# A change to a kernel

A Trainium2 kernel in raw Bass. Each change is traced through the code before it is run; then its result is given, and at the end why.

## The inputs

The reference program's inputs, by name, type and shape:

~~~text
x: float32 [12500, 16]
src: int32 [412500]
dst: int32 [412500]
edge_attr_8: float32 [412500, 8]
edge_weight: float32 [412500]
L0_gnn_W1: float32 [32, 16]
L0_gnn_b1: float32 [32]
L0_gnn_W2: float32 [16, 32]
L0_gnn_b2: float32 [16]
L1_gnn_node_enc_w0: float32 [16, 64]
L1_gnn_node_enc_b0: float32 [64]
L1_gnn_node_enc_w1: float32 [64, 64]
L1_gnn_node_enc_b1: float32 [64]
L1_gnn_node_enc_g: float32 [64]
L1_gnn_node_enc_beta: float32 [64]
L1_gnn_edge_enc_w0: float32 [8, 64]
L1_gnn_edge_enc_b0: float32 [64]
L1_gnn_edge_enc_w1: float32 [64, 64]
L1_gnn_edge_enc_b1: float32 [64]
L1_gnn_edge_enc_g: float32 [64]
L1_gnn_edge_enc_beta: float32 [64]
L1_gnn_edge_blk_w0: float32 [2, 192, 64]
L1_gnn_edge_blk_b0: float32 [2, 64]
L1_gnn_edge_blk_w1: float32 [2, 64, 64]
L1_gnn_edge_blk_b1: float32 [2, 64]
L1_gnn_edge_blk_g: float32 [2, 64]
L1_gnn_edge_blk_beta: float32 [2, 64]
L1_gnn_node_blk_w0: float32 [2, 128, 64]
L1_gnn_node_blk_b0: float32 [2, 64]
L1_gnn_node_blk_w1: float32 [2, 64, 64]
L1_gnn_node_blk_b1: float32 [2, 64]
L1_gnn_node_blk_g: float32 [2, 64]
L1_gnn_node_blk_beta: float32 [2, 64]
L1_gnn_dec_w0: float32 [64, 64]
L1_gnn_dec_b0: float32 [64]
L1_gnn_dec_w1: float32 [64, 16]
L1_gnn_dec_b1: float32 [16]
~~~

## The kernel

This version passes the check below. Parts that the changes do not touch are left out, as marked.

~~~python
import concourse.bass as bass
from concourse import mybir
from contextlib import ExitStack
F32, I32, BF16 = mybir.dt.float32, mybir.dt.int32, mybir.dt.bfloat16
ACT = mybir.ActivationFunctionType
ALU = mybir.AluOpType
AX = mybir.AxisListType
N = 12500
E = 412500
C = 98
NP = 128 * C
G = 8
NIT = 404
# ... lines 14 to 19 stand in the diff
TILE_SLOT = [SLOT_TILE.index(t) for t in range(G)]
ENGINES = ("tensor", "vector", "scalar", "gpsimd", "sync")
def in_block(nc, progs):
    with nc.Block() as block:
        for e, go in progs.items():
            {"tensor": block.tensor, "vector": block.vector, "scalar": block.scalar,
             "gpsimd": block.gpsimd, "sync": block.sync}[e](go)
class Flow:
    def __init__(self, nc, kept):
        self.nc, self.kept = nc, kept
        self.q = {e: [] for e in ENGINES}
    def count(self, name, by):
        sem, n = self.kept[name] if name in self.kept else (self.kept["ctx"].enter_context(self.nc.semaphore(f"f_{name}")), 0)
        self.kept[name] = (sem, n + by)
        return self.kept[name]
    def op(self, e, fn, *toks):
        tok = self.count(e, 1)
        self.q[e].append((toks, fn, tok[0], 1))
        return tok
    def dma(self, e, name, fn, *toks):
        tok = self.count("d_" + name, 16)
        self.q[e].append((toks, fn, tok[0], 16))
        return tok
    def wait(self, e, *toks):
        self.q[e].append((toks, None, None, 0))
    def emit(self, e, eng):
        seen = {}
        for toks, fn, sem, inc in self.q[e]:
# ... lines 48 to 53 left out
    def run(self, warm):
        def prog(e):
            def go(eng):
                if e == "scalar":
                    warm(eng)
                self.emit(e, eng)
            return go
        in_block(self.nc, {e: prog(e) for e in ENGINES if self.q[e]})
def bc(ap, shape):
    return ap.to_broadcast(shape)
def build(nc, a, out):
    ctx = ExitStack()
    with ctx:
        def sbuf(c, name, shape, dt=F32):
            return c.enter_context(nc.sbuf_tensor(name, shape, dt))
        def dram(name, shape, dt=F32):
            return nc.dram_tensor(name, shape, dt, kind="Internal").ap()
# ... lines 71 to 77 stand in the diff
        same_d = dram("same_d", (NT,))
        chain_d = dram("chain_d", (NT,))
        xs_d = dram("xs_d", (NP, 16))
        ys_d = dram("ys_d", (NP, 16))
# ... lines 82 to 84 left out
        z_d = dram("z_d", (NIT, 128, 512))
        r_d = dram("r_d", (NIT, 128, 512))
        ps = [ctx.enter_context(nc.psum_tensor(f"ps{i}", [128, 512], F32)) for i in range(6)]
        psw = ctx.enter_context(nc.psum_tensor("psw", [128, 1024], F32))
        ident = sbuf(ctx, "ident", [128, 128])
        iow = sbuf(ctx, "iow", [128, 128])
# ... lines 91 to 93 left out
        dlT = sbuf(ctx, "dlT", [128, NT])
        gidx = sbuf(ctx, "gidx", [128, C], I32)
        lidx = sbuf(ctx, "lidx", [128, NB], I32)
        basei = sbuf(ctx, "basei", [1, NT], I32)
        xf = sbuf(ctx, "xf", [128, C, 16])
        dis = sbuf(ctx, "dis", [128, C])
        cnt = sbuf(ctx, "cnt", [128, C])
        e_w1 = [sbuf(ctx, f"e_w1_{i}", [128, 128]) for i in range(3)]
        e_b1 = [sbuf(ctx, f"e_b1_{i}", [3, 512], BF16) for i in range(3)]
# ... lines 103 to 115 left out
        e_g = [sbuf(ctx, f"e_g{i}", [128, 64]) for i in range(3)]
        e_be = [sbuf(ctx, f"e_be{i}", [128, 64]) for i in range(3)]
        d_w0 = sbuf(ctx, "d_w0", [64, 64])
        d_w1 = sbuf(ctx, "d_w1", [64, 16])
        d_b1 = sbuf(ctx, "d_b1", [1, 16])
        g_w1 = sbuf(ctx, "g_w1", [16, 32])
# ... lines 122 to 127 stand in the diff
            eng.tensor_scalar(t.bitcast(I32), v.bitcast(I32), 1, None, ALU.arith_shift_right)
            eng.drain()
            eng.tensor_scalar(y.bitcast(I32), t.bitcast(I32), -1.0, MAGIC, ALU.mult, ALU.add)
            for _ in range(3):
                eng.drain()
                eng.tensor_tensor(t, y, y, ALU.mult)
                eng.drain()
                eng.scalar_tensor_tensor(out=m, in0=t, scalar=-0.5, in1=v, op0=ALU.mult, op1=ALU.mult)
                eng.drain()
                last = eng.scalar_tensor_tensor(out=y, in0=m, scalar=1.5, in1=y, op0=ALU.add, op1=ALU.mult)
# ... lines 138 to 146 stand in the diff
            t0 = f.op("gpsimd", lambda e: e.memset(ident[:, :], 0.0))
            t_id = f.op("gpsimd", lambda e: e.affine_select(
                out=ident[:, :], in_=ident[:, :], compare_op=ALU.not_equal, fill=1.0, base=0,
                pattern=[[-1, 128]], channel_multiplier=1), t0)
            iowi = sbuf(c, "iowi", [128, 128], I32)
            iopi = sbuf(c, "iopi", [128, 1], I32)
            ioti = sbuf(c, "ioti", [128, NB], I32)
            ionn = sbuf(c, "ionn", [C, 128], I32)
            t1 = f.op("gpsimd", lambda e: e.iota(iowi[:, :], pattern=[[1, 128]], base=0, channel_multiplier=0))
# ... lines 156 to 194 stand in the diff
                                                            op0=ALU.mult, op1=ALU.add), t, t3)
            hii = sbuf(c, "hii", [128, NB], I32)
# ... lines 197 to 204 stand in the diff
            tt = f.op("vector", lambda e: e.tensor_copy(lof[:, :], loi[:, :]), tt)
            def per(ap, n):
# ... lines 207 to 214 left out
            cum = sbuf(c, "cum", [C, 128])
# ... lines 216 to 228 left out
            tm = f.op("gpsimd", lambda e: e.affine_select(out=tri[:, :], in_=tri[:, :], compare_op=ALU.is_gt, fill=0.0,
                                                          base=0, pattern=[[1, C]], channel_multiplier=-1), tm)
# ... lines 231 to 233 left out
            tx = f.op("vector", lambda e: e.tensor_tensor_scan(gf[:, :], one2[:, :], mx[:, :], 0.0, ALU.mult, ALU.max), t)
# ... lines 235 to 239 left out
                     if C + 1 <= 128 else None, t)
            p3 = f.op("tensor", lambda e: e.matmul(ps[3][0:C, 0:1], row2[0:1, 0:C], ones[0:1, 0:1], start=True, stop=True), t)
# ... lines 242 to 247 stand in the diff
            t = f.op("vector", lambda e: e.tensor_tensor(gi[:, :], nn[:, :], cum[:, :], ALU.add), t, t6)
            t = f.dma("sync", "gi", lambda e: e.dma_start(gi_d.rearrange("(p n) -> p n", p=C), gi[:, :]), t)
# ... lines 250 to 255 stand in the diff
                return v.rearrange("(o f) -> o f", o=1)
            w1t = [sbuf(c, f"w1t{i}", [128, 64]) for i in range(6)]
# ... lines 258 to 303 left out
            load(d_b1[:, :], rowv(a["L1_gnn_dec_b1"]))
            load(g_w1[:, :], a["w1t"])
# ... lines 306 to 312 stand in the diff
                return f.op("vector", lambda e: e.tensor_copy(dst[64:128, 64:128], src[64:128, :]), tok, z)
            def parts3(name, dst, rest, W, times, tok):
                for k in range(3):
                    part = sbuf(c, f"{name}_p{k}", [1, W * times], BF16)
# ... lines 317 to 320 left out
                    if k < 2:
                        left = sbuf(c, f"{name}_r{k}", [1, W])
                        tok = f.op("vector", lambda e, left=left, rest=rest, part=part: e.tensor_tensor(
                            left[:, :], rest[:, :], part[:, 0:W], ALU.subtract), t)
                        rest = left
            for i in range(6):
                t = f.op("vector", lambda e, i=i: e.reduce_sum(mm[i][:, :], w1t[i][:, :], axis=AX.X), tw)
                t2 = f.op("vector", lambda e, i=i: e.reduce_sum(mb[i][:, :], b1t[i][:, :], axis=AX.X), tw)
                t = f.op("vector", lambda e, i=i: e.tensor_scalar(mm[i][:, :], mm[i][:, :], 1.0 / 64, None, ALU.mult), t)
                t2 = f.op("vector", lambda e, i=i: e.tensor_scalar(mb[i][:, :], mb[i][:, :], 1.0 / 64, None, ALU.mult), t2)
                if i < 3:
                    t = f.op("vector", lambda e, i=i: e.tensor_scalar(w1t[i][:, :], w1t[i][:, :], mm[i][:, 0:1], None, ALU.subtract), t)
                    t2 = f.op("vector", lambda e, i=i: e.tensor_scalar(b1t[i][:, :], b1t[i][:, :], mb[i][:, 0:1], None, ALU.subtract), t2)
                    bdiag(e_w1[i], w1t[i], t)
                    parts3(f"e{i}", e_b1[i], b1t[i], 64, 8, t2)
                else:
                    f.op("vector", lambda e, i=i: e.tensor_scalar(n_w1[i - 3][:, :], w1t[i][0:64, :], mm[i][0:64, 0:1], None, ALU.subtract), t)
                    t2 = f.op("vector", lambda e, i=i: e.tensor_scalar(b1t[i][:, :], b1t[i][:, :], mb[i][:, 0:1], None, ALU.subtract), t2)
# ... lines 339 to 348 left out
                parts3(f"b{s}", bab[s], both, 128, 4, t)
            for i, (g, s) in enumerate([(0, 0), (0, 1), (1, 1)]):
# ... lines 351 to 358 stand in the diff
            with eng.Fori(3, NIT // 4) as i:
                for b in range(4):
                    step(i * 4 + b, i, b)
            for j in range(NIT, NIT + tail):
                step(j, j // 4, j % 4)
        def stage(j, off):
            return not isinstance(j, int) or 0 <= j - off < NIT
        def done(eng, sem, j, off):
            v = j - (off - 1)
            if not isinstance(v, int) or v > 0:
                eng.wait_ge(sem, v)
# ... lines 370 to 376 left out
        iow8 = bc(iow[:, :].rearrange("p (o e) -> p o e", o=1), [128, G, 128])
        def onehot(eng, P, j):
# ... lines 379 to 417 stand in the diff
            FS = (64 if mlp else 0) + (FG if ew2 is not None else 0)
            FM = FS - FG if ew2 is not None else 64
            SP_ = 128 if FS == 80 else FS
            seg_rows = seg_d.rearrange("w t f -> w (t f)")
            with ExitStack() as c:
                def many(name, shape, dt=F32, n=2):
                    return [sbuf(c, f"{tag}_{name}{b}", shape, dt) for b in range(n)]
                def sem(name):
                    return c.enter_context(nc.semaphore(f"{tag}_{name}"))
# ... lines 427 to 430 left out
                P = many("P", [128, G, 128])
                R = many("R", [128, G, FS])
                sg = many("sg", [128, G * FS])
                s_m = sems("mark")
                s_ix, s_g, s_so = sems("ix", 4), sems("g", 4), sems("so")
                v_p, p_seg, a_seg = sem("vp"), sem("pseg"), sem("aseg")
# ... lines 437 to 455 left out
                def sp(eng):
                    def step(j, i, b):
# ... lines 458 to 484 left out
                        if stage(j, L_ST):
# ... lines 486 to 488 left out
                            eng.dma_start(seg_rows[:, bass.ds((j - L_ST) * (G * FS), G * FS)], sg[k][:, :]).then_inc(s_so[k], 16)
# ... lines 490 to 495 left out
                    for k in range(2):
                        eng.wait_ge(s_so[k], 16 * (NIT // 2))
                        if zout is not None:
                            eng.wait_ge(s_ro[k], 16 * (NIT // 2))
                def pool(eng):
                    def step(j, i, b):
                        if stage(j, L_GA):
                            k = (b - L_GA) % 4
                            landed(eng, s_ix, 1, i, b, L_GA)
                            if expand:
                                done(eng, v_add, j, L_GA + 4)
                            if ew2 is not None:
                                done(eng, v_msg, j, L_GA + 4)
                            settle(eng, s_m[1])
                            for s in range(G):
                                eng.indirect_dma_start(out=gt[k][:, s, :], out_offset=None, in_=table[:, :],
                                                       in_offset=bass.IndirectOffsetOnAxis(ap=ix[k][:, s:s + 1], axis=0),
                                                       ).then_inc(s_g[k], 16)
                    drive(eng, step, L_GA)
                def dve(eng):
                    def step(j, i, b):
                        if stage(j, L_ADD) and expand:
# ... lines 518 to 521 left out
                            eng.tensor_tensor(Gs[k][:, :], pexp[k], gt[k4][:, :, :].rearrange("p s f -> p (s f)"),
                                              ALU.add).then_inc(v_add, 1)
                        if stage(j, L_LN):
                            k, k4 = (b - L_LN) % 2, (b - L_LN) % 4
                            done(eng, p_seg, j, L_LN + 2)
                            onehot(eng, P[k], j - L_LN).then_inc(v_p, 1)
                            if ew2 is not None:
                                landed(eng, s_g, G, i, b, L_LN)
                                eng.tensor_tensor(R[k][:, :, FM:FS], gt[k4][:, :, :],
                                                  bc(ew2[:, bass.ds((j - L_LN) * G, G)].rearrange("p (s o) -> p s o", o=1),
                                                     [128, G, FG]), ALU.mult).then_inc(v_msg, 1)
                            if mlp:
# ... lines 534 to 542 left out
                                eng.tensor_tensor(R[k][:, :, 0:64], ps[2 + k][:, :].rearrange("p (s f) -> p s f", s=G),
                                                  bc(yy[:, :].rearrange("p (s o) -> p s o", o=1), [128, G, 64]),
                                                  ALU.mult).then_inc(v_ln, 1)
                    drive(eng, step, L_LN)
                def act(eng):
                    warm(eng)
                    def step(j, i, b):
                        if stage(j, L_PT) and expand:
                            landed(eng, s_dl, 1, i, b, L_PT)
                            done(eng, a_pt, j, L_PT + 1)
                            eng.activation(ab[:, :], dl[(b - L_PT) % 2][:, :], ACT.Abs, bias=iop[:, 0:1]).then_inc(a_ab, 1)
# ... lines 554 to 571 left out
                        if stage(j, L_SEG):
# ... lines 573 to 575 left out
                            eng.activation(sg[k][:, :].rearrange("p (t f) -> p t f", t=G),
                                           psw[:, 0:G * SP_].rearrange("p (t f) -> p t f", t=G)[:, :, 0:FS],
                                           ACT.Copy).then_inc(a_seg, 1)
                            if zout is not None:
                                done(eng, p_rt, j, L_SEG)
                                landed(eng, s_ro, 1, i, b, L_SEG + 2)
                                eng.activation(rT[k][:, :], ps[5][:, :], ACT.Copy).then_inc(a_rt, 1)
                    drive(eng, step, L_SEG)
                def pe(eng):
                    def step(j, i, b):
# ... lines 586 to 594 left out
                        if stage(j, L_PRE) and mlp:
# ... lines 596 to 607 left out
                            last.then_inc(p_pre, 1)
                        if stage(j, L_SEG):
# ... lines 610 to 620 left out
                            last.then_inc(p_seg, 1)
                            if zout is not None:
# ... lines 623 to 631 left out
                                last.then_inc(p_rt, 1)
                        if stage(j, L_EXP) and expand:
# ... lines 634 to 641 left out
                            last.then_inc(p_b, 1)
                    drive(eng, step, L_SEG)
                in_block(nc, {"sync": sp, "gpsimd": pool, "vector": dve, "scalar": act, "tensor": pe})
        SUM_COLS = 20
        def node_sums(f, c, tag, seg_d, FS, agg, meanwhile=None):
# ... lines 647 to 650 left out
            K = sbuf(c, f"{tag}_K", [FS, NT])
# ... lines 652 to 682 left out
        def sums_of(tag, seg_d, FS, agg):
            with ExitStack() as c:
                f = Flow(nc, kept)
                toks = node_sums(f, c, tag, seg_d, FS, agg)
                f.wait("gpsimd", *toks[SUM_COLS - 1::SUM_COLS], toks[-1])
                f.run(warm)
        def skewed(groups):
            groups, live, end = list(groups), [], object()
            while groups or live:
                live += groups[:1]
                groups = groups[1:]
                live = [g for g in live if next(g, end) is not end]
        GROUPS = [(g, min(4, C - g)) for g in range(0, C, 4)]
        def all16(ap):
            return ap[:, :, :].rearrange("p c f -> p (c f)")
        def b16(v):
            return bc(v[:, :].rearrange("p (c o) -> p c o", o=1), [128, C, 16])
        def norm16(f, x, t1, st, tok):
            t = f.op("vector", lambda e: e.reduce_sum(st[0][:, :], x[:, :, :], axis=AX.X), tok)
            t = f.op("vector", lambda e: e.tensor_scalar(st[1][:, :], st[0][:, :], 1.0 / 16, None, ALU.mult), t)
            t = f.op("vector", lambda e: e.tensor_tensor(x[:, :, :], x[:, :, :], b16(st[1]), ALU.subtract), t)
            t = f.op("vector", lambda e: e.tensor_tensor(t1[:, :, :], x[:, :, :], x[:, :, :], ALU.mult), t)
            t = f.op("vector", lambda e: e.reduce_sum(st[0][:, :], t1[:, :, :], axis=AX.X), t)
            t = f.op("vector", lambda e: e.tensor_scalar(st[1][:, :], st[0][:, :], 1.0 / 16, EPS, ALU.mult, ALU.add), t)
            t = f.op("vector", lambda e: newton(e, st[2][:, :], st[1][:, :], st[0][:, :], st[3][:, :]), t)
            return f.op("vector", lambda e: e.tensor_tensor(x[:, :, :], x[:, :, :], b16(st[2]), ALU.mult), t)
        def some(*toks):
            return [t for t in toks if t is not None]
        def transposed(f, src, g, m, K, bank, dst, src_tok, bank_free, dst_free, by="scalar"):
            for i in range(m):
                p = f.op("tensor", lambda e, i=i: e.matmul(bank[0:K, 128 * i:128 * i + 128], src(g + i), ident[:, :],
                                                           start=True, stop=True), *some(src_tok, bank_free))
# ... lines 715 to 822 stand in the diff
                w1, b1 = n_w1[stage_i], n_b1[stage_i]
                F_ = {}
                if edges is not None:
                    agg = sbuf(c, f"{tag}_agg", [128, C, 64])
# ... lines 827 to 834 left out
                def group(n, g, m):
                    k = n % 2
                    W = 128 * m
# ... lines 838 to 919 left out
                if nxt is not None:
                    f.wait("sync", F_[("AB", 0)], F_[("AB", 1)])
                if dec:
                    st = [sbuf(c, f"{tag}_st{i}", [128, C]) for i in range(4)]
                    t1 = sbuf(c, f"{tag}_t1", [128, C, 16])
# ... lines 925 to 928 left out
                    t = f.dma("sync", "out", lambda e: e.dma_start(
                        out[full * C:N, :].rearrange("(o c) f -> o (c f)", o=1),
# ... lines 931 to 936 stand in the diff
        edge_loop("s1", 64, ta_d, seg64_d, mlp=(e_w1[2], e_b1[2]), expand=True, zsrc=(z_d, r_d), zws=(zw[1], zw[2]))
        node_phase("n1", 128, lambda i: NA[:, i, :], nb_w0[1], n_b0[2], 2, True, dec=True, edges=2)
def kernel(**inputs):
# ... lines 940 to 945 left out
    def padded(x, fill):
        return _np.concatenate([x, _np.full((pad,) + x.shape[1:], fill, x.dtype)])
    def slots(x):
        x = x.reshape(NIT, 2, 4, 128).transpose(3, 0, 2, 1)
# ... lines 950 to 956 stand in the diff
    arr["dst_s"] = slots(dst)
    arr["dst_t"] = dst.reshape(NT, 128)
    base, last = dst[0::128], dst[127::128]
    arr["base_n"], arr["last_n"] = base, last
    arr["base_s"] = base.reshape(NIT, 2, 4).transpose(0, 2, 1).reshape(NT)
# ... lines 962 to 968 stand in the diff
    arr["w1t"], arr["w2t"] = v.pop("L0_gnn_W1").T, v.pop("L0_gnn_W2").T
    arr.update(v)
# ... lines 971 to 980 left out
~~~

## The check

Each version is built for the chip and then run in the instruction-level simulator with its race detector on. The run must end, and the outputs must be finite and agree with the reference within bounds. A version can fail by a data race, a semaphore race, a deadlock, NaN or inf, wrong values, a read of memory that it has not written, or a refusal by the build. The simulator fills memory that was never written with NaN and refuses most reads of bytes that still belong to an earlier tile.

## Change 1, to the kernel above

~~~diff
--- before.py
+++ after.py
@@ -14,6 +14,7 @@
 NT = NIT * G
 NB = 26
 NTL = NT - (NB - 1) * 128
+TABW = 258
 EPS = 1e-5
 MAGIC = 1597463007.0
 SLOT_TILE = [(s // 2) + 4 * (s % 2) for s in range(G)]
@@ -71,7 +72,10 @@
         kept = {"ctx": ctx}
         dl_d = dram("dl_d", (NT * 128,), BF16)
         gi_d = dram("gi_d", (NP,), I32)
-        seg4_d = dram("seg4_d", (128, NT, 4))
+        ti_d = dram("ti_d", (NP,), I32)
+        tab_d = dram("tab_d", (NT, TABW))
+        run_d = dram("run_d", (2, NT))
+        car_d = dram("car_d", (2, NT))
         seg80_d = dram("seg80_d", (128, NT, 80))
         seg16_d = dram("seg16_d", (128, NT, 16))
         seg64_d = dram("seg64_d", (128, NT, 64))
@@ -122,6 +126,9 @@
         g_b1 = sbuf(ctx, "g_b1", [32, 1])
         g_w2 = sbuf(ctx, "g_w2", [32, 16])
         g_b2 = sbuf(ctx, "g_b2", [128, 16])
+        NA = sbuf(ctx, "NA", [128, C, 128])
+        tidx = sbuf(ctx, "tidx", [128, C], I32)
+        nodei = sbuf(ctx, "nodei", [128, C], I32)
         def warm(eng):
             eng.activation(wrm[:, 1:2], wrm[:, 0:1], ACT.Silu)
         def newton(eng, y, v, t, m):
@@ -138,9 +145,6 @@
             return last
         with ExitStack() as c:
             f = Flow(nc, kept)
-            wsem = "w"
-            def load(dst, src, *toks):
-                return f.dma("sync", wsem, lambda eng: eng.dma_start(dst, src), *toks)
             f.op("vector", lambda e: e.memset(wrm[:, :], 0.5))
             f.op("vector", lambda e: e.memset(ones[:, :], 1.0))
             f.op("vector", lambda e: e.memset(ones3[:, :], 1.0))
@@ -156,39 +160,23 @@
             t2 = f.op("gpsimd", lambda e: e.iota(iopi[:, :], pattern=[[0, 1]], base=0, channel_multiplier=-1))
             t3 = f.op("gpsimd", lambda e: e.iota(ioti[:, :], pattern=[[128, NB]], base=0, channel_multiplier=1))
             t4 = f.op("gpsimd", lambda e: e.iota(ionn[:, :], pattern=[[1, 128]], base=0, channel_multiplier=128))
+            f.op("gpsimd", lambda e: e.iota(nodei[:, :], pattern=[[1, C]], base=0, channel_multiplier=C))
             t_iow = f.op("vector", lambda e: e.tensor_copy(iow[:, :], iowi[:, :]), t1)
             f.op("vector", lambda e: e.tensor_copy(iop[:, :], iopi[:, :]), t2)
-            dsl = sbuf(c, "dsl", [128, NT], I32)
-            bsl = sbuf(c, "bsl", [128, NT], I32)
-            lsl = sbuf(c, "lsl", [128, NT], I32)
-            dnat = sbuf(c, "dnat", [101, 32, 128], I32)
-            dlb = sbuf(c, "dlb", [101, 32, 128], BF16)
             bpq = sbuf(c, "bpq", [128, NB], I32)
             lpq = sbuf(c, "lpq", [128, NB], I32)
             zrow = sbuf(c, "zrow", [128, 64])
-            ld = f.dma("sync", "i0", lambda e: e.dma_start(dsl[:, :], a["dst_s"]))
-            ld = f.dma("sync", "i0", lambda e: e.dma_start(bsl[:, :], a["base_s"].partition_broadcast(128)))
-            t = f.op("vector", lambda e: e.tensor_tensor(dlT[:, :], dsl[:, :], bsl[:, :], ALU.subtract), ld)
-            ld = f.dma("sync", "i1", lambda e: e.dma_start(dnat[:, :, :], a["dst_t"].rearrange("(p q) e -> p q e", p=101)))
-            td = f.op("vector", lambda e: e.tensor_tensor(
-                dlb[:, :, :], dnat[:, :, :], bc(dnat[:, :, 0:1], [101, 32, 128]), ALU.subtract), ld)
-            f.dma("sync", "st", lambda e: e.dma_start(dl_d.rearrange("(p n) -> p n", p=101),
-                                                      dlb[:, :, :].rearrange("p q e -> p (q e)")), td)
-            ld = f.dma("sync", "i2", lambda e: e.dma_start(bsl[:, :], a["base_n"].partition_broadcast(128)), t)
-            ld = f.dma("sync", "i2", lambda e: e.dma_start(lsl[:, :], a["last_n"].partition_broadcast(128)))
-            f.op("vector", lambda e: e.tensor_scalar(basei[:, :], bsl[0:1, :], 64.0, None, ALU.mult), ld)
-            same = sbuf(c, "same", [128, NT])
-            chain = sbuf(c, "chain", [128, NT])
-            sz = f.op("vector", lambda e: e.memset(same[:, 0:1], 0.0))
-            t = f.op("vector", lambda e: e.tensor_tensor(same[:, 1:NT], bsl[:, 1:NT], lsl[:, 0:NT - 1], ALU.is_equal), ld)
-            sg = f.op("vector", lambda e: e.tensor_tensor(dsl[:, :].bitcast(F32), bsl[:, :], lsl[:, :], ALU.is_equal), ld, t)
-            cz = f.op("vector", lambda e: e.memset(chain[:, 0:1], 0.0))
-            t5 = f.op("vector", lambda e: e.tensor_tensor(chain[:, 1:NT], same[:, 1:NT],
-                                                          dsl[:, 0:NT - 1].bitcast(F32), ALU.mult), sg, t)
-            f.dma("sync", "st", lambda e: e.dma_start(same_d.rearrange("(o n) -> o n", o=1), same[0:1, :]), t, sz)
-            f.dma("sync", "st", lambda e: e.dma_start(chain_d.rearrange("(o n) -> o n", o=1), chain[0:1, :]), t5, cz)
             ld = f.dma("sync", "i3", lambda e: e.dma_start(bpq[:, :], a["base_pq"]))
             ld = f.dma("sync", "i3", lambda e: e.dma_start(lpq[:, :], a["last_pq"]))
+            room = NA[:, :, :].rearrange("p c f -> p (c f)")
+            tab = room[0:101, 0:32 * TABW].rearrange("p (q e) -> p q e", e=TABW)
+            msk = room[0:101, 32 * TABW:32 * TABW + 4096].rearrange("p (q e) -> p q e", e=128)
+            dnat, wnat = tab[:, :, 0:128].bitcast(I32), tab[:, :, 128:256]
+            bn, ln = sbuf(c, "bn", [2, NT], I32), sbuf(c, "ln", [2, NT], I32)
+            ld_d = f.dma("sync", "i1", lambda e: e.dma_start(dnat, a["dst_t"].rearrange("(p q) e -> p q e", p=101)))
+            ld_w = f.dma("sync", "i2", lambda e: e.dma_start(wnat, a["ew_t"].rearrange("(p q) e -> p q e", p=101)))
+            f.dma("sync", "i0", lambda e: e.dma_start(bn[:, :], a["base_n"].partition_broadcast(2)))
+            ld_n = f.dma("sync", "i0", lambda e: e.dma_start(ln[:, :], a["last_n"].partition_broadcast(2)))
             lf = sbuf(c, "lf", [128, NB])
             t = f.op("vector", lambda e: e.tensor_tensor(lf[:, :], lpq[:, :], bpq[:, :], ALU.subtract), ld)
             f.op("vector", lambda e: e.scalar_tensor_tensor(out=lidx[:, :], in0=lf[:, :], scalar=float(NT), in1=ioti[:, :],
@@ -197,8 +185,8 @@
             loi = sbuf(c, "loi", [128, NB], I32)
             hif = sbuf(c, "hif", [128, NB])
             lof = sbuf(c, "lof", [128, NB])
-            ohh = sbuf(c, "ohh", [128, NB, 128])
-            ohl = sbuf(c, "ohl", [128, NB, 128])
+            ohh = sbuf(c, "ohh", [128, NB, 128], BF16)
+            ohl = sbuf(c, "ohl", [128, NB, 128], BF16)
             t = f.op("vector", lambda e: e.tensor_scalar(hii[:, :], bpq[:, :], 7, None, ALU.arith_shift_right), ld)
             tt = f.op("vector", lambda e: e.tensor_scalar(loi[:, :], bpq[:, :], 127, None, ALU.bitwise_and), ld)
             t = f.op("vector", lambda e: e.tensor_copy(hif[:, :], hii[:, :]), t)
@@ -242,6 +230,10 @@
             t = f.op("vector", lambda e: e.tensor_copy(col[:, 0:1], ps[1][0:C, 0:1]), p1)
             t5 = f.op("vector", lambda e: e.tensor_copy(col[:, 1:2], ps[3][0:C, 0:1]), p3)
             t6 = f.op("vector", lambda e: e.tensor_scalar(cum[:, :], cum[:, :], col[:, 0:1], -1.0, ALU.add, ALU.add), t, p1)
+            ti = sbuf(c, "ti", [C, 128], I32)
+            t = f.op("vector", lambda e: e.tensor_copy(ti[:, :], cum[:, :]), t6)
+            t = f.dma("sync", "ti", lambda e: e.dma_start(ti_d.rearrange("(p n) -> p n", p=C), ti[:, :]), t)
+            f.dma("sync", "st", lambda e: e.dma_start(tidx[:, :], ti_d.rearrange("(p n) -> p n", p=128)), t)
             t7 = f.op("vector", lambda e: e.tensor_scalar(mx[:, :], gf[:, :], col[:, 1:2], None, ALU.max), t5, p2)
             t = f.op("vector", lambda e: e.tensor_tensor(gf[:, :], nn[:, :], mx[:, :], ALU.subtract), t7)
             t = f.op("vector", lambda e: e.tensor_scalar(nn[:, :], gf[:, :], 127.0, float(NT), ALU.min, ALU.mult), t)
@@ -250,6 +242,94 @@
             f.dma("sync", "st", lambda e: e.dma_start(gidx[:, :], gi_d.rearrange("(p n) -> p n", p=128)), t)
             t = f.op("vector", lambda e: e.memset(zrow[:, :], 0.0))
             f.dma("sync", "st", lambda e: e.dma_start(tb_d[NP:NP + 128, :], zrow[:, :]), t)
+            lastd = bc(dnat[:, :, 127:128], [101, 32, 128])
+            cn, es = sbuf(c, "cn", [101, 32]), sbuf(c, "es", [101, 32])
+            crs = sbuf(c, "crs", [101, 2, 32])
+            same, chain, runs = [sbuf(c, n, [2, NT]) for n in ("same", "chain", "runs")]
+            t = f.op("vector", lambda e: e.tensor_tensor(msk, dnat, lastd, ALU.is_equal), ld_d)
+            t1 = f.op("vector", lambda e: e.reduce_sum(cn[:, :], msk, axis=AX.X), t)
+            f.dma("sync", "rn", lambda e: e.dma_start(run_d[1, :].rearrange("(p q) -> p q", p=101), cn[:, :]), t1)
+            t = f.op("vector", lambda e: e.tensor_tensor(msk, msk, wnat, ALU.mult), t1, ld_w)
+            t = f.op("vector", lambda e: e.reduce_sum(es[:, :], msk, axis=AX.X), t)
+            tr = f.dma("sync", "rn", lambda e: e.dma_start(run_d[0, :].rearrange("(p q) -> p q", p=101), es[:, :]), t)
+            tr = f.dma("sync", "rl", lambda e: e.dma_start(runs[:, :], run_d), tr)
+            tb = f.op("vector", lambda e: e.tensor_scalar(basei[:, :], bn[0:1, :], 64.0, None, ALU.mult), ld_n)
+            sz = f.op("vector", lambda e: e.memset(same[:, 0:1], 0.0))
+            t = f.op("vector", lambda e: e.tensor_tensor(same[:, 1:NT], bn[:, 1:NT], ln[:, 0:NT - 1], ALU.is_equal), ld_n)
+            one = ln[:, :].bitcast(F32)
+            sg = f.op("vector", lambda e: e.tensor_tensor(one, bn[:, :], ln[:, :], ALU.is_equal), t, tb)
+            cz = f.op("vector", lambda e: e.memset(chain[:, 0:1], 0.0))
+            t5 = f.op("vector", lambda e: e.tensor_tensor(chain[:, 1:NT], same[:, 1:NT], one[:, 0:NT - 1], ALU.mult), sg)
+            f.dma("sync", "st", lambda e: e.dma_start(same_d.rearrange("(o n) -> o n", o=1), same[0:1, :]), t, sz)
+            f.dma("sync", "st", lambda e: e.dma_start(chain_d.rearrange("(o n) -> o n", o=1), chain[0:1, :]), t5, cz)
+            into = bn[:, :].bitcast(F32)
+            z = f.op("vector", lambda e: e.memset(into[:, 0:1], 0.0), sg)
+            t = f.op("vector", lambda e: e.tensor_tensor(into[:, 1:NT], runs[:, 0:NT - 1], same[:, 1:NT], ALU.mult), tr, t, sg)
+            t = f.op("vector", lambda e: e.tensor_tensor_scan(runs[:, :], chain[:, :], into, 0.0, ALU.mult, ALU.add), t, z, t5, cz)
+            t = f.dma("sync", "cr", lambda e: e.dma_start(car_d, runs[:, :]), t)
+            t = f.dma("sync", "cl", lambda e: e.dma_start(crs[:, :, :], car_d.rearrange("f (p q) -> p f q", p=101)), t)
+            t = f.op("vector", lambda e: e.tensor_copy(tab[:, :, 256:258], crs[:, :, :].rearrange("p f q -> p q f")), t)
+            f.dma("sync", "st", lambda e: e.dma_start(tab_d.rearrange("(p q) e -> p q e", p=101), tab), t)
+            f.wait("sync", kept["d_st"])
+            f.run(lambda eng: None)
+        cg = ctx.enter_context(ExitStack())
+        ew = sbuf(cg, "ew", [128, NT])
+        ys = sbuf(cg, "ys", [128, C, 16])
+        with ExitStack() as c:
+            f = Flow(nc, kept)
+            queues = ["sync", "scalar"]
+            def load(dst, src, *toks):
+                queues.reverse()
+                return f.dma(queues[0], "w", lambda eng: eng.dma_start(dst, src), *toks)
+            dsl = sbuf(c, "dsl", [128, NT], I32)
+            bsl = sbuf(c, "bsl", [128, NT], I32)
+            dlb = room[0:101, 32 * TABW:32 * TABW + 2048].bitcast(BF16).rearrange("p (q e) -> p q e", e=128)
+            DC = 7
+            gd = [sbuf(c, f"gd{b}", [128, DC, TABW]) for b in range(3)]
+            hit = [sbuf(c, f"hit{b}", [128, DC, 128]) for b in range(2)]
+            dsum = sbuf(c, "dsum", [128, C])
+            add2 = [sbuf(c, f"add2{b}", [128, DC, 2]) for b in range(2)]
+            dg, nt1, nt2, y = [sbuf(c, f"dg{i}", [128, C]) for i in range(4)]
+            xs = ys
+            def degrees():
+                used = [None] * 3
+                for n, lo in enumerate(range(0, C, DC)):
+                    m, k = min(DC, C - lo), n % 3
+                    for q in range(m):
+                        t = f.dma("gpsimd", f"g{k}", lambda e, k=k, q=q, lo=lo: e.indirect_dma_start(
+                            out=gd[k][:, q, :], out_offset=None, in_=tab_d,
+                            in_offset=bass.IndirectOffsetOnAxis(ap=tidx[:, lo + q:lo + q + 1], axis=0)), *([used[k]] if used[k] else []))
+                    dst, wt = gd[k][:, 0:m, 0:128].bitcast(I32), gd[k][:, 0:m, 128:256]
+                    h, ad = hit[n % 2][:, 0:m, :], add2[n % 2][:, 0:m, :]
+                    node = nodei[:, lo:lo + m].rearrange("p (c o) -> p c o", o=1)
+                    t1 = f.op("vector", lambda e, h=h, dst=dst, node=node, m=m: e.tensor_tensor(
+                        h, dst, bc(node, [128, m, 128]), ALU.is_equal), t)
+                    t2 = f.op("vector", lambda e, h=h, lo=lo, m=m: e.reduce_sum(cnt[:, lo:lo + m], h, axis=AX.X), t1)
+                    t3 = f.op("vector", lambda e, h=h, ad=ad, k=k, m=m: e.tensor_tensor(
+                        ad, gd[k][:, 0:m, 256:258], bc(h[:, :, 0:1], [128, m, 2]), ALU.mult), t1)
+                    t4 = f.op("vector", lambda e, h=h, wt=wt: e.tensor_tensor(h, h, wt, ALU.mult), t2, t3)
+                    used[k] = t4
+                    t5 = f.op("vector", lambda e, h=h, lo=lo, m=m: e.reduce_sum(dsum[:, lo:lo + m], h, axis=AX.X), t4)
+                    cv, dv = [v[:, lo:lo + m].rearrange("p (c o) -> p c o", o=1) for v in (cnt, dsum)]
+                    f.op("vector", lambda e, cv=cv, ad=ad: e.tensor_tensor(cv, cv, ad[:, :, 1:2], ALU.add), t3)
+                    t = f.op("vector", lambda e, dv=dv, ad=ad: e.tensor_tensor(dv, dv, ad[:, :, 0:1], ALU.add), t5)
+                return t
+            t_deg = degrees()
+            tw = load(xf[:, :, :], a["x"].rearrange("(p c) f -> p c f", p=128))
+            t = f.op("vector", lambda e: e.tensor_scalar(dg[:, :], dsum[:, :], 1.0, None, ALU.add), t_deg)
+            tp = f.op("vector", lambda e: e.tensor_scalar(dis[:, :], dg[:, :], 0.0, None, ALU.is_gt), t)
+            t = f.op("vector", lambda e: e.tensor_scalar(dg[:, :], dg[:, :], 1e-30, None, ALU.max), t, tp)
+            t = f.op("vector", lambda e: newton(e, y[:, :], dg[:, :], nt1[:, :], nt2[:, :]), t)
+            t = f.op("vector", lambda e: e.tensor_tensor(dis[:, :], dis[:, :], y[:, :], ALU.mult), t, tp)
+            t_xs = f.op("vector", lambda e: e.tensor_tensor(
+                xs[:, :, :], xf[:, :, :], bc(dis[:, :].rearrange("p (c o) -> p c o", o=1), [128, C, 16]), ALU.mult), t, tw)
+            ld = f.dma("sync", "i0", lambda e: e.dma_start(dsl[:, :], a["dst_s"]))
+            ld = f.dma("sync", "i0", lambda e: e.dma_start(bsl[:, :], a["base_s"].partition_broadcast(128)))
+            f.dma("sync", "st", lambda e: e.dma_start(ew[:, :], a["ew_s"]))
+            f.op("vector", lambda e: e.tensor_tensor(dlT[:, :], dsl[:, :], bsl[:, :], ALU.subtract), ld)
+            td = f.op("vector", lambda e: e.tensor_tensor(dlb, dnat, bc(dnat[:, :, 0:1], [101, 32, 128]), ALU.subtract))
+            f.dma("sync", "st", lambda e: e.dma_start(dl_d.rearrange("(p n) -> p n", p=101),
+                                                      dlb.rearrange("p q e -> p (q e)")), td)
             def colv(v):
                 return v.rearrange("(p o) -> p o", o=1)
             def rowv(v):
@@ -306,7 +386,7 @@
             load(g_b1[:, :], colv(a["L0_gnn_b1"]))
             load(g_w2[:, :], a["w2t"])
             load(g_b2[:, :], a["L0_gnn_b2"].partition_broadcast(128))
-            tw = load(xf[:, :, :], a["x"].rearrange("(p c) f -> p c f", p=128))
+            tw = kept["d_w"]
             def bdiag(dst, src, tok):
                 z = f.op("vector", lambda e: e.memset(dst[:, :], 0.0))
                 f.op("vector", lambda e: e.tensor_copy(dst[0:64, 0:64], src[0:64, :]), tok, z)
@@ -351,8 +431,10 @@
                 zt = sbuf(c, f"zt{i}", [128, 64])
                 t = f.op("vector", lambda e, g=g, s=s, zt=zt: e.tensor_scalar(zt[:, :], w0t[s][:, :], gct[g][:, 0:1], None, ALU.mult), tw)
                 bdiag(zw[i], zt, t)
+            f.dma("sync", "st", lambda e: e.dma_start(xs_d.rearrange("(p c) f -> p (c f)", p=128),
+                                                      xs[:, :, :].rearrange("p c f -> p (c f)")), t_xs)
             f.wait("sync", kept["d_st"], kept["d_w"])
-            f.run(lambda eng: None)
+            f.run(warm)
         def drive(eng, step, tail):
             for j in range(12):
                 step(j, j // 4, j % 4)
@@ -379,39 +461,6 @@
             return eng.tensor_tensor(P[:, :, :], iow8,
                                      bc(dlT[:, bass.ds(j * G, G)].rearrange("p (s o) -> p s o", o=1), [128, G, 128]),
                                      ALU.is_equal)
-        def degree_loop(ew4, segd, dlh, iowh):
-            iow8h = bc(iowh[:, :].rearrange("p (o e) -> p o e", o=1), [128, G, 128])
-            with ExitStack() as c:
-                P = [sbuf(c, f"dP{b}", [128, G, 128], BF16) for b in range(4)]
-                v_p, p_s, a_e, d_s = [c.enter_context(nc.semaphore(f"dg_{n}")) for n in ("p", "s", "e", "d")]
-                def dve(eng):
-                    def step(j, i, b):
-                        done(eng, p_s, j, 4)
-                        eng.tensor_tensor(P[b][:, :, :], iow8h,
-                                          bc(dlh[:, bass.ds(j * G, G)].rearrange("p (s o) -> p s o", o=1), [128, G, 128]),
-                                          ALU.is_equal).then_inc(v_p, 1)
-                    drive(eng, step, 0)
-                def pe(eng):
-                    def step(j, i, b):
-                        done(eng, v_p, j, 0)
-                        done(eng, a_e, j, 4)
-                        for s in range(G):
-                            t = SLOT_TILE[s]
-                            last = eng.matmul(ps[b][:, 4 * t:4 * t + 4], P[b][:, s, :],
-                                              ew4[:, bass.ds(j * G + s, 1), :].rearrange("p o f -> p (o f)"), start=True, stop=True)
-                        last.then_inc(p_s, 1)
-                    drive(eng, step, 0)
-                def act(eng):
-                    warm(eng)
-                    def step(j, i, b):
-                        done(eng, p_s, j, 0)
-                        eng.activation(segd[:, bass.ds(j * G, G), :].rearrange("p t f -> p (t f)"), ps[b][:, 0:4 * G],
-                                       ACT.Copy).then_inc(a_e, 1)
-                    drive(eng, step, 0)
-                    eng.wait_ge(a_e, NIT)
-                    eng.dma_start(seg4_d.rearrange("w t f -> w (t f)"), segd[:, :, :].rearrange("p t f -> p (t f)")).then_inc(d_s, 16)
-                    eng.wait_ge(d_s, 16)
-                in_block(nc, {"vector": dve, "tensor": pe, "scalar": act})
         L_IX, L_DL, L_BW, L_PT, L_EXP, L_ADD, L_Z, L_PRE, L_LN, L_SEG, L_ST = 0, 1, 2, 2, 3, 4, 4, 5, 6, 7, 8
         def edge_loop(tag, FG, table, seg_d, mlp=None, attr=False, expand=False, zsrc=(), zws=(), zout=None, ew2=None):
             L_GA = 2 if expand else 3
@@ -715,108 +764,70 @@
             if by == "scalar":
                 return f.op("scalar", lambda e: e.activation(dst[0:K, 0:128 * m], bank[0:K, 0:128 * m], ACT.Copy), p, *some(dst_free))
             return f.op("vector", lambda e: e.tensor_copy(dst[0:K, 0:128 * m], bank[0:K, 0:128 * m]), p, *some(dst_free))
-        NA = sbuf(ctx, "NA", [128, C, 128])
-        with ExitStack() as cg:
-            ew = sbuf(cg, "ew", [128, NT])
-            ys = sbuf(cg, "ys", [128, C, 16])
-            with ExitStack() as c:
-                ew4 = NA[:, :, :].rearrange("p c f -> p (c f)")[:, 0:2 * NT].bitcast(BF16).rearrange("p (t f) -> p t f", f=4)
-                segd = sbuf(c, "segd", [128, NT, 4])
-                dlh, iowh = sbuf(c, "dlh", [128, NT], BF16), sbuf(c, "iowh", [128, 128], BF16)
-                f = Flow(nc, kept)
-                def part(k):
-                    return ew4[:, :, k:k + 1].rearrange("p t o -> p (t o)")
-                f.op("vector", lambda e: e.tensor_copy(dlh[:, :], dlT[:, :]))
-                f.op("vector", lambda e: e.tensor_copy(iowh[:, :], iow[:, :]))
-                left = segd[:, :, 0:1].rearrange("p t o -> p (t o)")
-                t = f.dma("sync", "ew", lambda e: e.dma_start(ew[:, :], a["ew_s"]))
-                f.op("gpsimd", lambda e: e.memset(part(3), 1.0))
-                t1 = f.op("vector", lambda e: e.tensor_copy(part(0), ew[:, :]), t)
-                t = f.op("vector", lambda e: e.tensor_tensor(left, ew[:, :], part(0), ALU.subtract), t1)
-                t1 = f.op("vector", lambda e: e.tensor_copy(part(1), left), t)
-                f.op("vector", lambda e: e.tensor_tensor(part(2), left, part(1), ALU.subtract), t1)
-                f.run(warm)
-                degree_loop(ew4, segd, dlh, iowh)
-            with ExitStack() as c:
-                agg = sbuf(c, "agg4", [128, C, 4])
-                sums_of("ns4", seg4_d, 4, agg)
-                dg, t1, t2, y = [sbuf(c, f"dg{i}", [128, C]) for i in range(4)]
-                xs = sbuf(c, "xs0", [128, C, 16])
-                f = Flow(nc, kept)
-                f.op("vector", lambda e: e.tensor_copy(cnt[:, :].rearrange("p (c o) -> p c o", o=1), agg[:, :, 3:4]))
-                t = f.op("vector", lambda e: e.reduce_sum(dg[:, :], agg[:, :, 0:3], axis=AX.X))
-                t = f.op("vector", lambda e: e.tensor_scalar(dg[:, :], dg[:, :], 1.0, None, ALU.add), t)
-                tp = f.op("vector", lambda e: e.tensor_scalar(dis[:, :], dg[:, :], 0.0, None, ALU.is_gt), t)
-                t = f.op("vector", lambda e: e.tensor_scalar(dg[:, :], dg[:, :], 1e-30, None, ALU.max), t, tp)
-                t = f.op("vector", lambda e: newton(e, y[:, :], dg[:, :], t1[:, :], t2[:, :]), t)
-                t = f.op("vector", lambda e: e.tensor_tensor(dis[:, :], dis[:, :], y[:, :], ALU.mult), t, tp)
-                t = f.op("vector", lambda e: e.tensor_tensor(xs[:, :, :], xf[:, :, :], b16(dis), ALU.mult), t)
-                t = f.dma("sync", "o", lambda e: e.dma_start(xs_d.rearrange("(p c) f -> p (c f)", p=128), all16(xs)), t)
-                f.wait("sync", t)
-                f.run(warm)
-            edge_loop("g1", 16, xs_d, seg80_d, mlp=(e_w1[0], e_b1[0]), attr=True, zout=z_d, ew2=ew)
-            with ExitStack() as c:
-                agg = sbuf(c, "agg80", [128, C, 80])
-                sums_of("ns80", seg80_d, 80, agg)
-                tx = sbuf(c, "tx", [128, C, 16])
-                xT = [sbuf(c, f"c1x{i}", [16, 512]) for i in range(2)]
-                hT = [sbuf(c, f"c1h{i}", [32, 512]) for i in range(2)]
-                tmp = sbuf(c, "c1t", [128, C, 64])
-                f = Flow(nc, kept)
-                gb = bc(e_g[0][:, :].rearrange("p (o f) -> p o f", o=1), [128, C, 64])
-                bb = bc(e_be[0][:, :].rearrange("p (o f) -> p o f", o=1), [128, C, 64])
-                cb = bc(cnt[:, :].rearrange("p (c o) -> p c o", o=1), [128, C, 64])
-                t = f.op("vector", lambda e: e.tensor_tensor(tx[:, :, :], xf[:, :, :], b16(dis), ALU.mult))
-                t = f.op("vector", lambda e: e.tensor_tensor(tx[:, :, :], tx[:, :, :], agg[:, :, 64:80], ALU.add), t)
-                t = f.op("vector", lambda e: e.tensor_tensor(tx[:, :, :], tx[:, :, :], b16(dis), ALU.mult), t)
-                bf, xfree, hfree, hb, yb = [None] * 2, [None] * 2, [None] * 2, [None] * 2, [None] * 2
-                def group(n, g, m):
-                    k = n % 2
-                    ex = transposed(f, lambda i: tx[:, i, :], g, m, 16, ps[k], xT[k], t, bf[k], xfree[k], by="vector")
-                    bf[k] = ex
-                    yield
-                    p = f.op("tensor", lambda e: e.matmul(ps[2 + k][0:32, 0:128 * m], g_w1[:, :], xT[k][:, 0:128 * m],
-                                                          start=True, stop=True), ex, *some(hb[k]))
-                    xfree[k] = p
-                    h = f.op("scalar", lambda e: e.activation(hT[k][:, 0:128 * m], ps[2 + k][0:32, 0:128 * m], ACT.Relu,
-                                                              bias=g_b1[:, 0:1]), p, *some(hfree[k]))
-                    hb[k] = h
-                    yield
-                    for i in range(m):
-                        p = f.op("tensor", lambda e, i=i: e.matmul(ps[4 + k][:, 16 * i:16 * i + 16], hT[k][:, 128 * i:128 * i + 128],
-                                                                   g_w2[:, :], start=True, stop=True), h, *some(yb[k]))
-                    hfree[k] = p
-                    yb[k] = f.op("vector", lambda e: e.tensor_tensor(
-                        ys[:, g:g + m, :], ps[4 + k][:, 0:16 * m].rearrange("p (c f) -> p c f", f=16),
-                        bc(dis[:, g:g + m].rearrange("p (c o) -> p c o", o=1), [128, m, 16]), ALU.mult), p)
-                skewed(group(n, g, m) for n, (g, m) in enumerate(GROUPS))
-                t = f.dma("sync", "o", lambda e: e.dma_start(ys_d.rearrange("(p c) f -> p (c f)", p=128), all16(ys)), yb[0], yb[1])
-                f.wait("sync", t)
-                t1 = f.op("gpsimd", lambda e: e.tensor_tensor(NA[:, :, 64:128], agg[:, :, 0:64], gb, ALU.mult))
-                t2 = f.op("gpsimd", lambda e: e.tensor_tensor(tmp[:, :, :], cb, bb, ALU.mult))
-                f.op("gpsimd", lambda e: e.tensor_tensor(NA[:, :, 64:128], NA[:, :, 64:128], tmp[:, :, :], ALU.add), t1, t2)
-                f.run(warm)
-            edge_loop("g2", 16, ys_d, seg16_d, ew2=ew)
-            with ExitStack() as c:
-                agg = sbuf(c, "agg16", [128, C, 16])
-                sums_of("ns16", seg16_d, 16, agg)
-                f = Flow(nc, kept)
-                st = [sbuf(c, f"c2s{i}", [128, C]) for i in range(4)]
-                t1 = sbuf(c, "c2t", [128, C, 16])
-                b2 = bc(g_b2[:, :].rearrange("p (o f) -> p o f", o=1), [128, C, 16])
-                t = f.op("vector", lambda e: e.tensor_tensor(agg[:, :, :], agg[:, :, :], ys[:, :, :], ALU.add))
-                t = f.op("vector", lambda e: e.tensor_tensor(agg[:, :, :], agg[:, :, :], b16(dis), ALU.mult), t)
-                t = f.op("vector", lambda e: e.tensor_tensor(agg[:, :, :], agg[:, :, :], b2, ALU.add), t)
-                t = f.op("vector", lambda e: e.tensor_tensor(xf[:, :, :], xf[:, :, :], agg[:, :, :], ALU.add), t)
-                norm16(f, xf, t1, st, t)
-                f.run(warm)
+        edge_loop("g1", 16, xs_d, seg80_d, mlp=(e_w1[0], e_b1[0]), attr=True, zout=z_d, ew2=ew)
+        with ExitStack() as c:
+            agg = sbuf(c, "agg80", [128, C, 80])
+            sums_of("ns80", seg80_d, 80, agg)
+            tx = sbuf(c, "tx", [128, C, 16])
+            xT = [sbuf(c, f"c1x{i}", [16, 512]) for i in range(2)]
+            hT = [sbuf(c, f"c1h{i}", [32, 512]) for i in range(2)]
+            tmp = sbuf(c, "c1t", [128, C, 64])
+            f = Flow(nc, kept)
+            gb = bc(e_g[0][:, :].rearrange("p (o f) -> p o f", o=1), [128, C, 64])
+            bb = bc(e_be[0][:, :].rearrange("p (o f) -> p o f", o=1), [128, C, 64])
+            cb = bc(cnt[:, :].rearrange("p (c o) -> p c o", o=1), [128, C, 64])
+            t = f.op("vector", lambda e: e.tensor_tensor(tx[:, :, :], xf[:, :, :], b16(dis), ALU.mult))
+            t = f.op("vector", lambda e: e.tensor_tensor(tx[:, :, :], tx[:, :, :], agg[:, :, 64:80], ALU.add), t)
+            t = f.op("vector", lambda e: e.tensor_tensor(tx[:, :, :], tx[:, :, :], b16(dis), ALU.mult), t)
+            bf, xfree, hfree, hb, yb = [None] * 2, [None] * 2, [None] * 2, [None] * 2, [None] * 2
+            def group(n, g, m):
+                k = n % 2
+                ex = transposed(f, lambda i: tx[:, i, :], g, m, 16, ps[k], xT[k], t, bf[k], xfree[k], by="vector")
+                bf[k] = ex
+                yield
+                p = f.op("tensor", lambda e: e.matmul(ps[2 + k][0:32, 0:128 * m], g_w1[:, :], xT[k][:, 0:128 * m],
+                                                      start=True, stop=True), ex, *some(hb[k]))
+                xfree[k] = p
+                h = f.op("scalar", lambda e: e.activation(hT[k][:, 0:128 * m], ps[2 + k][0:32, 0:128 * m], ACT.Relu,
+                                                          bias=g_b1[:, 0:1]), p, *some(hfree[k]))
+                hb[k] = h
+                yield
+                for i in range(m):
+                    p = f.op("tensor", lambda e, i=i: e.matmul(ps[4 + k][:, 16 * i:16 * i + 16], hT[k][:, 128 * i:128 * i + 128],
+                                                               g_w2[:, :], start=True, stop=True), h, *some(yb[k]))
+                hfree[k] = p
+                yb[k] = f.op("vector", lambda e: e.tensor_tensor(
+                    ys[:, g:g + m, :], ps[4 + k][:, 0:16 * m].rearrange("p (c f) -> p c f", f=16),
+                    bc(dis[:, g:g + m].rearrange("p (c o) -> p c o", o=1), [128, m, 16]), ALU.mult), p)
+            skewed(group(n, g, m) for n, (g, m) in enumerate(GROUPS))
+            t = f.dma("sync", "o", lambda e: e.dma_start(ys_d.rearrange("(p c) f -> p (c f)", p=128), all16(ys)), yb[0], yb[1])
+            f.wait("sync", t)
+            t1 = f.op("gpsimd", lambda e: e.tensor_tensor(NA[:, :, 64:128], agg[:, :, 0:64], gb, ALU.mult))
+            t2 = f.op("gpsimd", lambda e: e.tensor_tensor(tmp[:, :, :], cb, bb, ALU.mult))
+            f.op("gpsimd", lambda e: e.tensor_tensor(NA[:, :, 64:128], NA[:, :, 64:128], tmp[:, :, :], ALU.add), t1, t2)
+            f.run(warm)
+        edge_loop("g2", 16, ys_d, seg16_d, ew2=ew)
+        with ExitStack() as c:
+            agg = sbuf(c, "agg16", [128, C, 16])
+            sums_of("ns16", seg16_d, 16, agg)
+            f = Flow(nc, kept)
+            st = [sbuf(c, f"c2s{i}", [128, C]) for i in range(4)]
+            t1 = sbuf(c, "c2t", [128, C, 16])
+            b2 = bc(g_b2[:, :].rearrange("p (o f) -> p o f", o=1), [128, C, 16])
+            t = f.op("vector", lambda e: e.tensor_tensor(agg[:, :, :], agg[:, :, :], ys[:, :, :], ALU.add))
+            t = f.op("vector", lambda e: e.tensor_tensor(agg[:, :, :], agg[:, :, :], b16(dis), ALU.mult), t)
+            t = f.op("vector", lambda e: e.tensor_tensor(agg[:, :, :], agg[:, :, :], b2, ALU.add), t)
+            t = f.op("vector", lambda e: e.tensor_tensor(xf[:, :, :], xf[:, :, :], agg[:, :, :], ALU.add), t)
+            norm16(f, xf, t1, st, t)
+            f.run(warm)
         def node_phase(tag, K, src, w0, b0, stage_i, add, nxt=None, dec=False, edges=None):
             with ExitStack() as c:
                 f = Flow(nc, kept)
                 def two(name, shape):
                     return [sbuf(c, f"{tag}_{name}{b}", shape) for b in range(2)]
                 xT, hT, sq, rr = two("xT", [K, 512]), two("hT", [64, 512]), two("sq", [128, 4, 64]), two("rr", [128, 4, 64])
-                nT, AB = two("nT", [64, 512]), two("AB", [128, 4, 128])
+                nT = two("nT", [64, 512])
+                AB = two("AB", [128, 4, 128]) if nxt is not None else None
                 d2 = two("d2", [64, 512]) if dec else None
                 sc = [two(n, [128, 4]) for n in ("ss", "vv", "yy", "tt", "mm")]
                 fin = sbuf(c, f"{tag}_fin", [128, C, 16]) if dec else None
@@ -931,6 +942,7 @@
                         fin[full:full + 1, 0:N - full * C, :].rearrange("p c f -> p (c f)")), t)
                     f.wait("sync", t)
                 f.run(warm)
+        cg.close()
         node_phase("ne", 16, lambda i: xf[:, i, :], n_w0, n_b0[0], 0, False, nxt=0)
         edge_loop("s0", 64, ta_d, seg64_d, mlp=(e_w1[1], e_b1[1]), expand=True, zsrc=(z_d,), zws=(zw[0],), zout=r_d)
         node_phase("n0", 128, lambda i: NA[:, i, :], nb_w0[0], n_b0[1], 1, True, nxt=1, edges=1)
@@ -950,7 +962,7 @@
         return _np.ascontiguousarray(x.reshape(128, NT))
     src = padded(v.pop("src"), 0)
     dst = padded(v.pop("dst"), N)
-    ew = slots(padded(v.pop("edge_weight"), 0))
+    ew = padded(v.pop("edge_weight"), 0)
     attr = padded(v.pop("edge_attr_8"), 0).reshape(NIT, 2, 4 * 128, 8).transpose(0, 1, 3, 2)
     arr = {}
     arr["src_s"] = slots(src).reshape(128, NIT, G).transpose(1, 0, 2)
@@ -962,7 +974,7 @@
     for n, x in (("base_pq", base), ("last_pq", last)):
         x = _np.concatenate([x, _np.full(NB * 128 - NT, 16000, x.dtype)])
         arr[n] = x.reshape(NB, 128).T
-    arr["ew_s"] = ew
+    arr["ew_s"], arr["ew_t"] = slots(ew), ew.reshape(NT, 128)
     arr["attr_t"] = attr.reshape(NIT, 16, 512)
     x = v.pop("x")
     arr["x"] = _np.concatenate([x, _np.zeros((NP - N, 16), x.dtype)])
~~~

### Trace

1. Hunks in order.
- Constant `TABW = 258`. DRAM: `seg4_d` goes; `ti_d`, `tab_d`, `run_d`, `car_d` come.
- `NA`, `tidx`, `nodei` are allocated at the top.
- The sync-only `load` leaves the first block; an iota fills `nodei`.
- The old dst/base loads go; `tab`, `msk`, `dnat`, `wnat` are views of `NA`; `bn`, `ln` are [2, NT].
- `ohh`, `ohl` become BF16.
- `ti`, then DMAs "ti" and "st", fill `tidx`.
- The run/carry chain uses "rn", "rl", "cr", "cl", then `f.run`.
- Second block: `load` alternates two queues on name "w"; `degrees()` uses "g0".."g2"; then `dis`, `xs`, `dlT`, `dlb`.
- `tw = kept["d_w"]`; the `xs_d` store; `f.run(warm)`.
- `degree_loop` and the old "ns4" phase go; `AB` becomes conditional; `cg.close()`; host arrays `ew_s`, `ew_t`.

2. Views of `NA`. A row has 98*128 = 12544 floats. `tab` takes 32*258 = 8256; `msk` ends at 8256 + 4096 = 12352. `dlb` takes 2048 floats from 8256, over `msk`, as 4096 bf16. `msk` is dead by the second block, and `td` reads only `dnat`, in `tab`. All are inside the row.

3. First block, the tile rows. `msk` is written after `ld_d`, summed by `t1`, and multiplied in place after `t1, ld_w`. "rn" counts 16, then 32; only 32 is awaited, the total. "i0" is awaited at 32, "i3" at 32, "i1" and "i2" at 16 each, again totals. "ti", "rl", "cr", "cl" have one DMA each.

4. Does `one = ln[:, :].bitcast(F32)` overwrite `ln` too early? `sg` waits for `t` (the `same` compare, the other reader) and `tb`. `into` overwrites `bn` after `sg`, and `tb` is before it. The scan waits for `t, z, t5, cz`; its inputs are complete. `tab[:, :, 256:258]` is copied after "cl", and the `tab_d` store waits for that copy. `f.wait("sync", kept["d_st"])` closes the store before the second block gathers from it.

5. Meaning of the carry. For a node that is the base of its tile, `h[:, :, 0:1]` is 1 and the entries 256:258 add the run from earlier tiles; otherwise they are multiplied by 0. `into[n] = runs[n-1]*same[n]`, with `chain[n] = same[n]*one[n-1]`, carries across tiles holding one node only. `run_d[0]` is the weight sum, `run_d[1]` the count; `ad[:, :, 1:2]` goes to `cnt` and 0:1 to `dsum`. The roles match. Lines 231 to 233, which hold the scan that builds `cum`, are left out, so the exact index for a node below the first base is not established here.

6. `degrees()`: 98/7 = 14 chunks, three `gd` buffers. Chunk 0: seven gathers bring g0 to 112, and `t1` waits for 112. Chunk 3 reuses g0; each gather waits for `used[0] = t4` of chunk 0, and `t4` waits for `t2, t3`, the other readers of `gd[0]` being `t1` and `t3`. So g0 is settled at 112 before the next increments, which end at 224. Chunk 13 uses k = 1 in the same way.

7. `hit[n % 2]`: does `t1` of chunk n+2 overwrite while `t5` of chunk n reads? The vector count is cumulative. `t2` of chunk n+1 waits for `t1` of chunk n+1, a higher number than `t5` of chunk n. `add2` has its last reader just before that `t1`, which closes it too. `cv` is added after `t3`, numbered above `t2`, which wrote `cnt`.

8. The `load` helper. It reverses `["sync", "scalar"]` first, so load 1, `tw = load(xf...)`, goes to "scalar" with token (d_w, 16). Load 2 goes to sync, load 3 to scalar, and so on, all through `self.count("d_w", 16)`: one semaphore. `t_xs` on vector takes `t, tw`, hence a wait d_w >= 16, an intermediate value. Can other increments meet it?

9. Sync side first. Before load 2, sync's list holds the i0 loads, the `ew` store-named load, and the `dl_d` DMA, which waits for `td`. `td` is a vector instruction queued after `t_xs`. So sync issues load 2 only after `t_xs` has passed its wait. That half closes.

10. Scalar side. Its list is load 1, load 3, load 5 and so on. The printed loads such as `load(d_b1[:, :], rowv(...))`, `load(g_w1[:, :], a["w1t"])`, `load(g_b1...)`, `load(g_w2...)`, `load(g_b2...)` pass no tokens; five consecutive calls put at least two on scalar. They carry no wait of their own for vector. Lines 258 to 303 hold the rest and are unseen, but the printed ones carry no wait. Nothing printed makes scalar wait for `t_xs`, since the `xs_d` store that waits for it is on sync.

11. Is order on the scalar queue enough? The Trainium skill's DMA page on bandwidth and descriptors says a DMA runs on up to 16 engines that finish independently, that completion is not FIFO per issuing engine, and that two in-flight DMAs sharing a semaphore can let a wait pass before the first has landed. Numbers: load 1 may have posted 12 of its 16 while load 3 posts 4; d_w = 16, and `xs = xf * dis` may read partitions of `xf` that have not landed. On HWDGE a small load such as `rowv`, of few engines, posts 16 - k at once, which makes it easier. The vector wait at 16 is therefore met by different increments.

12. Does `t_deg` shield it? Vector reaches `t_xs` only after 14 gather chunks, so `xf` has normally landed. That is time, not order: no gather depends on d_w. It keeps the values probably right, while the wait remains ambiguous. Formerly `tw` was the xf load placed last, the full total, so this intermediate wait is new.

13. Remaining places. `tw = kept["d_w"]` after the loads is the full total; later users are sound. `td` has no token, but `dnat` was loaded in a finished block and nothing rewrites `tab`. `xs = ys` is stored to `xs_d` after `t_xs`, under "st", awaited in total at the end. "i0" continues from 32 to 64 and is awaited at 64. `cg.close()` comes after the last user of `ew` and `ys`. `AB` under `nxt is not None` has hidden users. Space: in the first block `NA` adds 50176 B, while two NT rows' worth (`dsl`..`chain` five rows, against `bn`..`runs` five) is neutral, `dnat` and `dlb` free 24576, and `ohh`/`ohl` free 13312; the net of about 12 KiB has no printed total.

14. Weighing. The degree arithmetic, buffer reuse and aliases hold as far as printed. The one open fault is `t_xs` waiting for d_w >= 16 while later scalar-queue loads add to the same semaphore with nothing ordering them after that wait. It exists on every schedule as an ambiguous wait, whether or not stale `xf` is read. The forecast is a semaphore race.

Verdict before the run: it fails with a semaphore race (chance of passing: 17 in 100).

### Result

The version failed with a semaphore race.

~~~text
SemaphoreRace: DVE (I-458) waits for semaphore $117 f_d_w >= 16, which can be met by Activation (I-645) (incremented it to 16) and also by Activation (I-669) (incremented it to 400): on hardware the wait may pass after either.
~~~

## Trying a fix

Steps 8 to 11 found this: DVE (I-458) is `t_xs` waiting for `f_d_w` >= 16, Activation (I-645) is the `xf` load, and Activation (I-669), at 400 = 25 * 16, is likely the 25th load on scalar. `xf` needs a semaphore of its own.

~~~diff
--- before.py
+++ after.py
@@ -316,5 +316,5 @@
                 return t
             t_deg = degrees()
-            tw = load(xf[:, :, :], a["x"].rearrange("(p c) f -> p c f", p=128))
+            tw = f.dma("scalar", "xf", lambda e: e.dma_start(xf[:, :, :], a["x"].rearrange("(p c) f -> p c f", p=128)))
             t = f.op("vector", lambda e: e.tensor_scalar(dg[:, :], dsum[:, :], 1.0, None, ALU.add), t_deg)
             tp = f.op("vector", lambda e: e.tensor_scalar(dis[:, :], dg[:, :], 0.0, None, ALU.is_gt), t)
~~~

Only the `xf` load now increments `f_d_xf`, so its wait at 16 is the total. The remaining users of `f_d_w` take `kept["d_w"]` after the printed loads, again a total. The patch costs one semaphore and swaps the queues of the other loads, which are all awaited at the end. The gather and "i0" waits follow settled counts. What remains is a second fault behind the first, in left-out lines, or wrong values in the carry; both look unlikely. Chance of passing: 85 in 100.

The patched version passed the check.

The pass confirms that a semaphore counting only the `xf` load cures the fault; the patched version was not run on a chip. The patch adds no wait and keeps the two-queue loads, at the price of one semaphore. "The remaining users of `f_d_w`" covers the printed ones only; uses in left-out lines were a guess. That I-669 is the 25th load on scalar stays likely, not shown. The printed lines show no other place to mend.

## Why change 1 failed

The rule is in the message and in the Trainium skill's page on DMA bandwidth and descriptors: engines finish independently, and DMAs in flight that share a semaphore can fill each other's count. Before the change all loads were on sync and the `xf` load came last, so its token was the total.

On a chip `xs` could read stale `xf`. The long gather chain before it makes that unlikely, but orders nothing (not run).

The trace in hindsight. The forecast was right. Steps 8 to 11 decided it, and their conclusion holds.

Step 13 is false in "the net of about 12 KiB". 50176 − 24576 − 13312 = 12288 bytes leaves out `tidx`, `nodei`, `ti`, `cn`, `es` and `crs`, 1808 bytes more, which makes 14096. The tiles that leave the first block for the second, such as `w1t`, free space there and are uncounted too. The verdict did not use it.

The pass of the patched version settles the doubts about space and, within the check's bounds, about the degree values, whose `cum` lines were left out. Step 10 left lines 258 to 303 open; the value 400 shows that at least 25 loads share the semaphore, not how many there are in all.

To carry over. When a helper puts many DMAs on one semaphore and a load is moved to the front with its token used early, check, queue by queue, that every later increment of that semaphore is ordered after that wait or after the increments that it counts. If one queue is held by neither, give the early load its own semaphore or make that queue wait.
